# Pool-engine constants, unit diagonals and row numbers rearranged so that Q7 cores do not meet on SBUF partitions

A Trainium2 kernel in raw Bass, reviewed for correctness before it was run.

## The reference

~~~python
import numpy as np
import jax
import jax.numpy as jnp
def _softmax(x, axis=-1):
    return jax.nn.softmax(x, axis=axis)
def _gelu(x):
    return jax.nn.gelu(x, approximate=True)
def _silu(x):
    return jax.nn.silu(x)
def _sigmoid(x):
    return jax.nn.sigmoid(x)
def _layernorm(x, axis=-1, eps=1e-05):
    m = jnp.mean(x, axis=axis, keepdims=True)
    v = jnp.var(x, axis=axis, keepdims=True)
    return (x - m) / jnp.sqrt(v + eps)
def _scatter_add(tgt, idx, src, axis=0):
    return tgt.at[idx].add(src)
def _segment_sum(src, seg, n):
    return jax.ops.segment_sum(src, seg, n)
kernel_name = 'mk_seq_preln_d2_jaxref_r8_344705'
def setup_inputs(seed: int=0):
    np.random.seed(seed)
    _w = jnp.asarray
    def _L0_attn_setup():
        import jax, jax.numpy as jnp
        import numpy as np
        B, T, D = (2, 512, 128)
        H, HD = (16, 64)
        KV = H * HD
        def _l2norm(t, eps=1e-06):
            return t * jax.lax.rsqrt(jnp.sum(t * t, axis=-1, keepdims=True) + eps)
        key = jax.random.key(seed)
        ks = jax.random.split(key, 6)
        sc = lambda k, shape, s: jax.random.normal(k, shape, jnp.float32) * s
        return {'x': sc(ks[0], (B, T, D), 1.0), 'W_in': sc(ks[1], (D, 4 * KV), D ** (-0.5)), 'W_ba': sc(ks[2], (D, 2 * H), D ** (-0.5)), 'conv_w': sc(ks[3], (3 * KV, 1, 4), 0.5), 'dt_bias': jnp.ones((H,), jnp.float32), 'A_log': jnp.log(jax.random.uniform(ks[4], (H,), jnp.float32, 0.001, 16.0)), 'norm_w': jnp.ones((HD,), jnp.float32), 'W_o': sc(ks[5], (KV, D), KV ** (-0.5))}
    _L0_attn_in = _L0_attn_setup()
    def _L0_ffn_setup():
        import jax, jax.numpy as jnp
        import numpy as np
        H = 128
        I = 256
        E = 8
        B, S = (2, 128)
        def _swiglu(x, wg, wu, wd):
            return jax.nn.silu(x @ wg) * (x @ wu) @ wd
        key = jax.random.key(seed)
        ks = jax.random.split(key, 8)
        sc_h = 1.0 / np.sqrt(H)
        sc_i = 1.0 / np.sqrt(I)
        return {'hidden_states': jax.random.normal(ks[0], (B, S, H), jnp.float32), 'gate_w': jax.random.normal(ks[1], (H, E), jnp.float32) * sc_h, 'sh_gate': jax.random.normal(ks[2], (H, I), jnp.float32) * sc_h, 'sh_up': jax.random.normal(ks[3], (H, I), jnp.float32) * sc_h, 'sh_down': jax.random.normal(ks[4], (I, H), jnp.float32) * sc_i, 'rt_gate': jax.random.normal(ks[5], (E, H, I), jnp.float32) * sc_h, 'rt_up': jax.random.normal(ks[6], (E, H, I), jnp.float32) * sc_h, 'rt_down': jax.random.normal(ks[7], (E, I, H), jnp.float32) * sc_i}
    _L0_ffn_in = _L0_ffn_setup()
    def _L1_attn_setup():
        import jax, jax.numpy as jnp
        import numpy as np
        B, L, D, H, W = (2, 128, 128, 16, 64)
        DH = D // H
        key = jax.random.key(seed)
        ks = jax.random.split(key, 7)
        scale = 0.02
        return {'x': jax.random.normal(ks[0], (B, L, D), dtype=jnp.float32), 'Wq': jax.random.normal(ks[1], (D, D), dtype=jnp.float32) * scale, 'Wk': jax.random.normal(ks[2], (D, D), dtype=jnp.float32) * scale, 'Wv': jax.random.normal(ks[3], (D, D), dtype=jnp.float32) * scale, 'Wo': jax.random.normal(ks[4], (D, D), dtype=jnp.float32) * scale, 'last_k_init': jax.random.normal(ks[5], (W - 1, H, DH), dtype=jnp.float32), 'last_v_init': jax.random.normal(ks[6], (W - 1, H, DH), dtype=jnp.float32)}
    _L1_attn_in = _L1_attn_setup()
    def _L1_ffn_setup():
        import jax, jax.numpy as jnp
        import numpy as np
        D = 128
        H = 16
        DK = D // H
        E = 8
        DFF = 4 * D
        TOPK = 2
        EPS = 1e-05
        def _layernorm(x, g, b):
            m = jnp.mean(x, axis=-1, keepdims=True)
            v = jnp.mean(jnp.square(x - m), axis=-1, keepdims=True)
            return (x - m) * jax.lax.rsqrt(v + EPS) * g + b
        key = jax.random.key(seed)
        ks = jax.random.split(key, 16)
        s_in = 1.0 / np.sqrt(D)
        s_ff = 1.0 / np.sqrt(DFF)
        return {'x': jax.random.normal(ks[0], (2, 256, D), dtype=jnp.float32), 'ln1_g': jnp.ones((D,), jnp.float32), 'ln1_b': jnp.zeros((D,), jnp.float32), 'w_qkv': jax.random.normal(ks[1], (D, 3 * D), jnp.float32) * s_in, 'b_qkv': jnp.zeros((3 * D,), jnp.float32), 'w_o': jax.random.normal(ks[2], (D, D), jnp.float32) * s_in, 'b_o': jnp.zeros((D,), jnp.float32), 'ln2_g': jnp.ones((D,), jnp.float32), 'ln2_b': jnp.zeros((D,), jnp.float32), 'gate_w': jax.random.normal(ks[3], (D, E), jnp.float32) * s_in, 'gate_b': jnp.zeros((E,), jnp.float32), 'W1': jax.random.normal(ks[4], (E, D, DFF), jnp.float32) * s_in, 'b1': jnp.zeros((E, DFF), jnp.float32), 'W2': jax.random.normal(ks[5], (E, DFF, D), jnp.float32) * s_ff, 'b2': jnp.zeros((E, D), jnp.float32)}
    _L1_ffn_in = _L1_ffn_setup()
    _d = {'L0_attn_x': _L0_attn_in['x'], 'L0_attn_W_in': _L0_attn_in['W_in'], 'L0_attn_W_ba': _L0_attn_in['W_ba'], 'L0_attn_conv_w': _L0_attn_in['conv_w'], 'L0_attn_dt_bias': _L0_attn_in['dt_bias'], 'L0_attn_A_log': _L0_attn_in['A_log'], 'L0_attn_norm_w': _L0_attn_in['norm_w'], 'L0_attn_W_o': _L0_attn_in['W_o'], 'L0_ffn_gate_w': _L0_ffn_in['gate_w'], 'L0_ffn_sh_gate': _L0_ffn_in['sh_gate'], 'L0_ffn_sh_up': _L0_ffn_in['sh_up'], 'L0_ffn_sh_down': _L0_ffn_in['sh_down'], 'L0_ffn_rt_gate': _L0_ffn_in['rt_gate'], 'L0_ffn_rt_up': _L0_ffn_in['rt_up'], 'L0_ffn_rt_down': _L0_ffn_in['rt_down'], 'L1_attn_Wq': _L1_attn_in['Wq'], 'L1_attn_Wk': _L1_attn_in['Wk'], 'L1_attn_Wv': _L1_attn_in['Wv'], 'L1_attn_Wo': _L1_attn_in['Wo'], 'L1_attn_last_k_init': _L1_attn_in['last_k_init'], 'L1_attn_last_v_init': _L1_attn_in['last_v_init'], 'L1_ffn_ln1_g': _L1_ffn_in['ln1_g'], 'L1_ffn_ln1_b': _L1_ffn_in['ln1_b'], 'L1_ffn_w_qkv': _L1_ffn_in['w_qkv'], 'L1_ffn_b_qkv': _L1_ffn_in['b_qkv'], 'L1_ffn_w_o': _L1_ffn_in['w_o'], 'L1_ffn_b_o': _L1_ffn_in['b_o'], 'L1_ffn_ln2_g': _L1_ffn_in['ln2_g'], 'L1_ffn_ln2_b': _L1_ffn_in['ln2_b'], 'L1_ffn_gate_w': _L1_ffn_in['gate_w'], 'L1_ffn_gate_b': _L1_ffn_in['gate_b'], 'L1_ffn_W1': _L1_ffn_in['W1'], 'L1_ffn_b1': _L1_ffn_in['b1'], 'L1_ffn_W2': _L1_ffn_in['W2'], 'L1_ffn_b2': _L1_ffn_in['b2']}
    _x0 = _d['L0_attn_x']
    _d['L0_attn_x'] = jax.random.normal(jax.random.fold_in(jax.random.key(seed), 1), (32, 256, 128), dtype=_x0.dtype)
    del _x0
    return _d
def reference(L0_attn_x, L0_attn_W_in, L0_attn_W_ba, L0_attn_conv_w, L0_attn_dt_bias, L0_attn_A_log, L0_attn_norm_w, L0_attn_W_o, L0_ffn_gate_w, L0_ffn_sh_gate, L0_ffn_sh_up, L0_ffn_sh_down, L0_ffn_rt_gate, L0_ffn_rt_up, L0_ffn_rt_down, L1_attn_Wq, L1_attn_Wk, L1_attn_Wv, L1_attn_Wo, L1_attn_last_k_init, L1_attn_last_v_init, L1_ffn_ln1_g, L1_ffn_ln1_b, L1_ffn_w_qkv, L1_ffn_b_qkv, L1_ffn_w_o, L1_ffn_b_o, L1_ffn_ln2_g, L1_ffn_ln2_b, L1_ffn_gate_w, L1_ffn_gate_b, L1_ffn_W1, L1_ffn_b1, L1_ffn_W2, L1_ffn_b2):
    def _L0_attn_ref(x, W_in, W_ba, conv_w, dt_bias, A_log, norm_w, W_o):
        import jax, jax.numpy as jnp
        import numpy as np
        B, T, D = (2, 512, 128)
        H, HD = (16, 64)
        KV = H * HD
        def _l2norm(t, eps=1e-06):
            return t * jax.lax.rsqrt(jnp.sum(t * t, axis=-1, keepdims=True) + eps)
        Bb, Tt, _ = x.shape
        qkvz = x @ W_in
        q, k, v, z = jnp.split(qkvz, 4, axis=-1)
        b, a = jnp.split(x @ W_ba, 2, axis=-1)
        qkv = jnp.concatenate([q, k, v], axis=-1).transpose(0, 2, 1)
        qkv = jax.lax.conv_general_dilated(qkv, conv_w, window_strides=(1,), padding=[(3, 0)], feature_group_count=3 * KV, dimension_numbers=('NCH', 'OIH', 'NCH'))
        qkv = jax.nn.silu(qkv).transpose(0, 2, 1)
        q, k, v = jnp.split(qkv, 3, axis=-1)
        rs = lambda t: t.reshape(Bb, Tt, H, HD)
        q, k, v, z = (rs(q), rs(k), rs(v), rs(z))
        beta = jax.nn.sigmoid(b)
        A = jnp.exp(jnp.maximum(A_log, -2.3))
        g = -A * jax.nn.softplus(a + dt_bias)
        q = _l2norm(q) * HD ** (-0.5)
        k = _l2norm(k)
        tm = lambda t: jnp.swapaxes(t, 0, 1)
        def step(S, inp):
            qt, kt, vt, gt, bt = inp
            S = S * jnp.exp(gt)[..., None, None]
            pred = jnp.einsum('bhk,bhkv->bhv', kt, S)
            S = S + jnp.einsum('bhk,bhv->bhkv', kt, (vt - pred) * bt[..., None])
            o = jnp.einsum('bhk,bhkv->bhv', qt, S)
            return (S, o)
        S0 = jnp.zeros((Bb, H, HD, HD), jnp.float32)
        _, y = jax.lax.scan(step, S0, (tm(q), tm(k), tm(v), tm(g), tm(beta)))
        y = jnp.swapaxes(y, 0, 1)
        y = y * jax.lax.rsqrt(jnp.mean(y * y, axis=-1, keepdims=True) + 1e-06)
        y = norm_w * y * jax.nn.silu(z)
        return y.reshape(Bb, Tt, KV) @ W_o
    def _L0_ffn_ref(hidden_states, gate_w, sh_gate, sh_up, sh_down, rt_gate, rt_up, rt_down):
        import jax, jax.numpy as jnp
        import numpy as np
        H = 128
        I = 256
        E = 8
        B, S = (2, 128)
        def _swiglu(x, wg, wu, wd):
            return jax.nn.silu(x @ wg) * (x @ wu) @ wd
        b, s, h = hidden_states.shape
        x = hidden_states.reshape(-1, h)
        logits = x @ gate_w
        top_val = jnp.max(logits, axis=-1, keepdims=True)
        top_id = jnp.argmax(logits, axis=-1)
        score = jax.nn.sigmoid(top_val)
        xs = x * score
        g = jnp.einsum('th,ehi->eti', xs, rt_gate)
        u = jnp.einsum('th,ehi->eti', xs, rt_up)
        act = jax.nn.silu(g) * u
        y = jnp.einsum('eti,eih->eth', act, rt_down)
        onehot = jax.nn.one_hot(top_id, E, dtype=x.dtype)
        routed = jnp.einsum('eth,te->th', y, onehot)
        shared = _swiglu(x, sh_gate, sh_up, sh_down)
        return (shared + routed).reshape(b, s, h)
    def _L1_attn_ref(x, Wq, Wk, Wv, Wo, last_k_init, last_v_init):
        import jax, jax.numpy as jnp
        import numpy as np
        B, L, D, H, W = (2, 128, 128, 16, 64)
        DH = D // H
        b, l, d = x.shape
        w1, h, dh = last_k_init.shape
        w = w1 + 1
        q = (x @ Wq.T).reshape(b, l, h, dh)
        k = (x @ Wk.T).reshape(b, l, h, dh)
        v = (x @ Wv.T).reshape(b, l, h, dh)
        last_k = jnp.broadcast_to(last_k_init[None], (b, w1, h, dh))
        last_v = jnp.broadcast_to(last_v_init[None], (b, w1, h, dh))
        k_pad = jnp.concatenate([last_k, k], axis=1)
        v_pad = jnp.concatenate([last_v, v], axis=1)
        idx = jnp.arange(l)[:, None] + jnp.arange(w)[None, :]
        k_win = k_pad[:, idx]
        v_win = v_pad[:, idx]
        scores = jnp.einsum('blhd,blwhd->blwh', q, k_win) * dh ** (-0.5)
        attn = jax.nn.softmax(scores, axis=2)
        out = jnp.einsum('blwh,blwhd->blhd', attn, v_win).reshape(b, l, d)
        return out @ Wo.T
    def _L1_ffn_ref(x, ln1_g, ln1_b, w_qkv, b_qkv, w_o, b_o, ln2_g, ln2_b, gate_w, gate_b, W1, b1, W2, b2):
        import jax, jax.numpy as jnp
        import numpy as np
        D = 128
        H = 16
        DK = D // H
        E = 8
        DFF = 4 * D
        TOPK = 2
        EPS = 1e-05
        def _layernorm(x, g, b):
            m = jnp.mean(x, axis=-1, keepdims=True)
            v = jnp.mean(jnp.square(x - m), axis=-1, keepdims=True)
            return (x - m) * jax.lax.rsqrt(v + EPS) * g + b
        B, S, _ = x.shape
        h = _layernorm(x, ln1_g, ln1_b)
        qkv = h @ w_qkv + b_qkv
        q, k, v = jnp.split(qkv, 3, axis=-1)
        q = q.reshape(B, S, H, DK)
        k = k.reshape(B, S, H, DK)
        v = v.reshape(B, S, H, DK)
        scores = jnp.einsum('bqhd,bkhd->bhqk', q, k) / np.sqrt(DK)
        attn = jax.nn.softmax(scores, axis=-1)
        o = jnp.einsum('bhqk,bkhd->bqhd', attn, v).reshape(B, S, D)
        x = x + o @ w_o + b_o
        h = _layernorm(x, ln2_g, ln2_b).reshape(B * S, D)
        logits = h @ gate_w + gate_b
        topv, topi = jax.lax.top_k(logits, TOPK)
        gw = jax.nn.softmax(topv, axis=-1)
        ew = jnp.sum(jax.nn.one_hot(topi, E, dtype=h.dtype) * gw[..., None], axis=1)
        hid = jax.nn.relu(jnp.einsum('td,edf->etf', h, W1) + b1[:, None, :])
        out_e = jnp.einsum('etf,efd->etd', hid, W2) + b2[:, None, :]
        moe = jnp.einsum('etd,te->td', out_e, ew)
        return x + moe.reshape(B, S, D)
    x = L0_attn_x
    x = x + _L0_attn_ref(_layernorm(x, axis=-1), L0_attn_W_in, L0_attn_W_ba, L0_attn_conv_w, L0_attn_dt_bias, L0_attn_A_log, L0_attn_norm_w, L0_attn_W_o)
    x = x + _L0_ffn_ref(_layernorm(x, axis=-1), L0_ffn_gate_w, L0_ffn_sh_gate, L0_ffn_sh_up, L0_ffn_sh_down, L0_ffn_rt_gate, L0_ffn_rt_up, L0_ffn_rt_down)
    x = x + _L1_attn_ref(_layernorm(x, axis=-1), L1_attn_Wq, L1_attn_Wk, L1_attn_Wv, L1_attn_Wo, L1_attn_last_k_init, L1_attn_last_v_init)
    x = x + _L1_ffn_ref(_layernorm(x, axis=-1), L1_ffn_ln1_g, L1_ffn_ln1_b, L1_ffn_w_qkv, L1_ffn_b_qkv, L1_ffn_w_o, L1_ffn_b_o, L1_ffn_ln2_g, L1_ffn_ln2_b, L1_ffn_gate_w, L1_ffn_gate_b, L1_ffn_W1, L1_ffn_b1, L1_ffn_W2, L1_ffn_b2)
    return x
_drawn_inputs = setup_inputs
def setup_inputs(seed=0):
    import zlib
    import numpy as np
    out = dict(_drawn_inputs(seed))
    spreads = {'L0_attn_dt_bias': (1.0, 0.2),
     'L0_attn_norm_w': (1.0, 0.2),
     'L1_ffn_ln1_g': (1.0, 0.2),
     'L1_ffn_ln1_b': (0.0, 0.1),
     'L1_ffn_b_qkv': (0.0, 0.1),
     'L1_ffn_b_o': (0.0, 0.1),
     'L1_ffn_ln2_g': (1.0, 0.2),
     'L1_ffn_ln2_b': (0.0, 0.1),
     'L1_ffn_gate_b': (0.0, 0.1),
     'L1_ffn_b1': (0.0, 0.35),
     'L1_ffn_b2': (0.0, 0.329)}
    factors = {'L1_attn_Wq': 8.0,
     'L1_attn_Wk': 8.0,
     'L1_attn_Wv': 4.578,
     'L1_attn_Wo': 3.684,
     'L1_attn_last_k_init': 8.0,
     'L1_attn_last_v_init': 4.234}
    for name, (base, spread) in spreads.items():
        noise = np.random.default_rng([zlib.crc32(name.encode()), seed]).standard_normal(out[name].shape)
        drawn = base * np.exp(spread * noise) if base else spread * noise
        out[name] = jnp.asarray(drawn.astype(out[name].dtype))
    for name, factor in factors.items():
        out[name] = (out[name] * factor).astype(out[name].dtype)
    return out
~~~

## The kernel before

This version failed with a data race:

~~~text
RaceCondition: Serialization hazard (Pool instruction with Q7 core 4 writing SBUF partitions 64-79 then Pool instruction with Q7 core 0 writing SBUF partitions 64-79): the earlier instruction is Pool instruction #49 and engine Pool is only synchronized with Pool instructions through #47 when the current instruction issues; two Q7 cores both reading, or both writing, the same 16 SBUF partitions at the same time can corrupt data and hang the Pool engine (seen on trn2 hardware). Make the Pool engine wait for the earlier instruction's completion before it issues the current one.
Earlier instruction:
I-344 :  PL Memset out=[dt.float32@gate_lower_set:[[128, 128], [1, 128]]] mode=Const constant=1065353216  update:S[gate_pstep]++1
Current instruction:
I-347 :  PL Memset out=[dt.float32@gate_total_set+16384:[[256, 64], [1, 128]]] mode=Const constant=0 
~~~

Parts that the change does not touch are left out, as marked.

~~~python
from contextlib import ExitStack
import concourse.bass as bass
from concourse import mybir
from concourse.alu_op_type import AluOpType as ALU
F32 = mybir.dt.float32
BF16 = mybir.dt.bfloat16
ACT = mybir.ActivationFunctionType
AX = mybir.AxisListType.X
P = 128
TPB = 2
NB = 2
BS = P // NB
STEPS = NB * TPB
BIG = 1.0e30
class Signal:
    def __init__(self, ctx, nc, name, per):
        self.sem = ctx.enter_context(nc.semaphore(name))
        self.per = per
    def at(self, turn, n):
        assert n > -self.per, (self.per, n)
        return turn * self.per + (self.per + n)
class Ring:
# ... lines 23 to 46 left out
def start_signals(engine, *signals):
    for s in signals:
        engine.sem_inc(s.sem, s.per)
def lone_wait(engine, sem, value, passed):
    engine.wait_ge(sem, value)
    engine.sem_inc(passed, 1)
def constants(nc, sb):
# ... lines 54 to 57 left out
    with ExitStack() as ctx:
        step = ctx.enter_context(nc.semaphore("const_step"))
        block = ctx.enter_context(nc.Block())
        @block.gpsimd
        def _(pool):
# ... lines 63 to 66 left out
            for m in (c["ident"], c["identb"]):
                pool.affine_select(out=m[:, :], in_=m[:, :], compare_op=ALU.not_equal, fill=1.0, base=0,
                                   pattern=[[-1, P]], channel_multiplier=1).then_inc(step, 1)
            pool.wait_ge(step, 5)
    return c
def loading(ctx, nc, pairs, tag):
    done = ctx.enter_context(nc.semaphore(f"loaded_{tag}"))
# ... lines 74 to 78 left out
def norm_stats(nc, c, x_sb, mr, tiles, eps, tag, twice=None, arrive=None, take=None, sync=None, pool_first=None,
# ... lines 80 to 83 left out
    with ExitStack() as ctx:
        st = ctx.enter_context(nc.sbuf_tensor(f"stats_{tag}", [P, tiles, 6], F32))
        t = ctx.enter_context(nc.sbuf_tensor(f"stats_parts_{tag}", [P, 5, tiles], F32))
        var = later or ctx.enter_context(nc.sbuf_tensor(f"variance_{tag}", [P, 2, tiles], F32))
        if take:
            back, choices = take
            got = ctx.enter_context(nc.sbuf_tensor("taken_" + tag, [P, choices, tiles, P], F32))
        arrived = [ctx.enter_context(nc.semaphore(f"arrived_{tag}{i}")) for i in range(parts if arrive or take else 0)]
        added = ctx.enter_context(nc.semaphore(f"added_{tag}"))
        counted = ctx.enter_context(nc.semaphore(f"counted_{tag}"))
        step = ctx.enter_context(nc.semaphore(f"stats_step_{tag}"))
        var_ready = ctx.enter_context(nc.semaphore(f"var_ready_{tag}"))
        powered = ctx.enter_context(nc.semaphore(f"powered_{tag}"))
# ... lines 97 to 121 left out
        def _(dve):
# ... lines 123 to 125 left out
            for i in range(parts):
                T = slice(i * n, (i + 1) * n)
# ... lines 128 to 138 left out
                T = slice((i - 1) * n, (i + 1) * n)
# ... lines 140 to 164 left out
        def _(pool):
# ... lines 166 to 168 left out
            for i in range(1 if later else 2):
                T = slice(0, 2 * TPB) if later else slice(i * half, (i + 1) * half)
# ... lines 171 to 178 left out
PAIRS = H0 // 2
KV = H0 * D0
TAPS = 4
LEVELS = 6
HB = 4
NHB = H0 // HB
HALF_H = H0 // 2
SUMS_AT = BS
BIAS_AT = SUMS_AT + 3 * NB
ROWS = BIAS_AT + 3 * H0
LOADS = 4
def delta_weights(ctx, nc, W_in, conv_w, wc):
    parts = 4
    n = 2 * KV // parts
    win = ctx.enter_context(nc.sbuf_tensor("win_stage", [P, 2, n], F32))
    cw = ctx.enter_context(nc.sbuf_tensor("cw_stage", [P, 2, n, TAPS], F32))
    loaded = [ctx.enter_context(nc.semaphore(f"cw_loaded{i}")) for i in range(2)]
    used = ctx.enter_context(nc.semaphore("cw_used"))
    halved = ctx.enter_context(nc.semaphore("win_halved"))
# ... lines 198 to 223 left out
def delta_gates(nc, c, w, x_all, mr, gates, decay_rows, tiles, beside):
# ... lines 225 to 227 left out
    with ExitStack() as ctx:
        def sb(name, shape, dt=F32):
            return ctx.enter_context(nc.sbuf_tensor(name, shape, dt))
# ... lines 231 to 241 left out
        G = sb("gate_sums", [P, cols])
# ... lines 243 to 246 left out
        kept = ctx.enter_context(nc.semaphore("gate_kept"))
        turned_sums = ctx.enter_context(nc.semaphore("gate_turned_sums"))
        tb = [ctx.enter_context(nc.psum_tensor(f"gate_tb{i}", [P, per, P], F32)) for i in range(2)]
        bb = [ctx.enter_context(nc.psum_tensor(f"gate_bb{i}", [P, 512], F32)) for i in range(2)]
        gs = [ctx.enter_context(nc.psum_tensor(f"gate_gs{i}", [P, 512], F32)) for i in range(4)]
        loads = ctx.enter_context(nc.semaphore("gate_loads"))
# ... lines 253 to 257 left out
        dstep = ctx.enter_context(nc.semaphore("gate_dstep"))
        astep = ctx.enter_context(nc.semaphore("gate_astep"))
        pstep = ctx.enter_context(nc.semaphore("gate_pstep"))
        sums = ctx.enter_context(nc.semaphore("gate_sums"))
# ... lines 262 to 265 left out
        D_LOGS, D_BETA, D_SUMS = 9, 6, 9
        D_BIAS = D_SUMS + 2 * nh
        D_PARTS = D_BIAS + 4 * nh
        D_ALL = D_PARTS + 4 * nh
        A_BETA, A_GATES = 5, 5 + 2 * nh
# ... lines 271 to 290 left out
                sp.dma_start(bias_rows[i, 0:tiles, :, :].rearrange("(k t) h n -> (t h) k n", t=P // H0),
                             three[:, 1, i, :].rearrange("p (k n) -> p k n", n=P)).then_inc(kept, 16)
            sp.wait_ge(kept, (6 * NB + 6) * 16)
            beside[1](sp)
        @block.gpsimd
        def _(pool):
            pool.memset(ups[:, :], 1.0).then_inc(pstep, 1)
            pool.memset(low[:, :], 1.0).then_inc(pstep, 1)
            pool.memset(none[:, :], 0.0).then_inc(pstep, 1)
            for s in range(NB):
                for r in range(NB):
                    pool.memset(total[r * BS:(r + 1) * BS, s, :], float(r == s))
            pool.wait_ge(pstep, 3)
            pool.affine_select(out=ups[:, :], in_=ups[:, :], compare_op=ALU.is_ge, fill=0.0, base=0,
                               pattern=[[1, P]], channel_multiplier=-1).then_inc(pstep, 1)
            pool.affine_select(out=low[:, :], in_=low[:, :], compare_op=ALU.is_gt, fill=0.0, base=0,
                               pattern=[[-1, P]], channel_multiplier=1).then_inc(pstep, 1)
            pool.wait_ge(pstep, 5)
            for s in range(NB):
                own = slice(s * BS, (s + 1) * BS)
                pool.affine_select(out=ups[:, own], in_=ups[:, own], compare_op=ALU.is_ge, fill=0.0, base=-s * BS,
                                   pattern=[[0, BS]], channel_multiplier=1).then_inc(pstep, 1)
                pool.affine_select(out=low[:, own], in_=low[:, own], compare_op=ALU.is_gt, fill=0.0, base=(s + 1) * BS,
                                   pattern=[[0, BS]], channel_multiplier=-1).then_inc(pstep, 1)
            pool.wait_ge(pstep, 5 + 2 * NB)
            for s in range(NB):
# ... lines 317 to 323 left out
        def _(pe):
# ... lines 325 to 349 left out
            g_all = logs[:, :, :].rearrange(flat)
            def turned(i, of):
                for k in range(half // P):
                    mm = pe.transpose(bb[i][:, k * P:(k + 1) * P], of[:, i * half + k * P:i * half + (k + 1) * P],
# ... lines 354 to 375 left out
        def _(act):
# ... lines 377 to 397 left out
            for i in range(nh):
                act.wait_ge(sums, 2 * i + 2)
                T = slice(i * half // H0, (i + 1) * half // H0)
# ... lines 401 to 403 left out
            for s in range(NB):
                for i in range(nh):
                    act.wait_ge(sums, 2 * nh + s * nh + i + 1)
                    T = slice(i * half // H0, (i + 1) * half // H0)
# ... lines 408 to 416 left out
        def _(dve):
# ... lines 418 to 463 left out
            for of in range(2):
                for i in range(nh):
                    dve.wait_ge(turned_sums, (of + 1) * nh + i + 1)
                    at = slice(i * half, (i + 1) * half)
                    rest = tmp[:, of, :, :].rearrange(flat)[:, at]
                    dve.tensor_copy(three[:, of, 0, at], bb[i][:, 0:half]).then_inc(dstep, 1)
                    dve.wait_ge(dstep, n + 1)
                    dve.tensor_tensor(rest, bb[i][:, 0:half], three[:, of, 0, at], ALU.subtract).then_inc(dstep, 1)
                    dve.wait_ge(dstep, n + 2)
                    dve.tensor_copy(three[:, of, 1, at], rest).then_inc(dstep, 1)
                    dve.wait_ge(dstep, n + 3)
                    dve.tensor_tensor(three[:, of, 2, at], rest, three[:, of, 1, at], ALU.subtract).then_inc(dstep, 1)
                    n += 4
            dve.wait_ge(astep, A_GATES)
# ... lines 478 to 480 left out
def level_masks(ctx, nc, c):
    HALF = P // 2
    m0, compact = c["mask0"], c["masks"]
    m = ctx.enter_context(nc.sbuf_tensor("masks_whole", [P, LEVELS, P], BF16))
    step = ctx.enter_context(nc.semaphore("mask_step"))
    def gpsimd(pool):
# ... lines 487 to 489 left out
        for l in range(LEVELS):
# ... lines 491 to 495 left out
            pool.affine_select(out=v, in_=v, compare_op=ALU.is_ge, fill=0.0, base=-s,
                               pattern=[[-2 * s, n2], [0, 2 * s]][n2 == 1:], channel_multiplier=1).then_inc(step, 1)
            pool.wait_ge(step, n + 2)
            pool.affine_select(out=v, in_=v, compare_op=ALU.is_ge, fill=0.0, base=2 * s - 1,
                               pattern=[[2 * s, n2], [0, 2 * s]][n2 == 1:], channel_multiplier=-1).then_inc(step, 1)
            pool.wait_ge(step, n + 3)
            pool.affine_select(out=m[:, l, :], in_=m[:, l, :], compare_op=ALU.not_equal, fill=1.0, base=0,
                               pattern=[[-1, P]], channel_multiplier=1).then_inc(step, 1)
            n += 4
        pool.wait_ge(step, n)
# ... lines 506 to 512 left out
def decay_constants(ctx, nc, c):
    weights, moving = c["rows_w"], c["rows_m"]
    step = ctx.enter_context(nc.semaphore("decay_constants"))
    def gpsimd(pool):
# ... lines 517 to 520 left out
        for t in range(TPB):
            v = weights[0:BS, t, :].rearrange("p (s j) -> p s j", s=NB)
            pool.affine_select(out=v, in_=v, compare_op=ALU.not_equal, fill=1.0, base=0, pattern=[[0, NB], [-1, BS]],
                               channel_multiplier=1).then_inc(step, 1)
            v = moving[0:BS, t, :].rearrange("p (h i) -> p h i", h=H0)
            pool.affine_select(out=v, in_=v, compare_op=ALU.is_ge, fill=-BIG, base=0, pattern=[[0, H0], [1, BS]],
                               channel_multiplier=-1).then_inc(step, 1)
            n += 2
        for i in range(3):
            pool.wait_ge(step, n)
            for t in range(TPB):
                for s in range(NB):
                    v = weights[0:ROWS, t, s * BS:(s + 1) * BS]
                    pool.affine_select(out=v, in_=v, compare_op=ALU.not_equal, fill=1.0, base=-(SUMS_AT + i * NB + s),
                                       pattern=[[0, BS]], channel_multiplier=1).then_inc(step, 1)
                v = moving[0:ROWS, t, :].rearrange("p (h i) -> p h i", h=H0)
                pool.affine_select(out=v, in_=v, compare_op=ALU.not_equal, fill=1.0, base=-(BIAS_AT + i * H0),
                                   pattern=[[-1, H0], [0, BS]], channel_multiplier=1).then_inc(step, 1)
            n += TPB * (NB + 1)
        pool.wait_ge(step, n)
# ... lines 541 to 577 left out
def delta_attention(nc, c, w, x_all, mr, gates, decay_rows, turns, sendings):
    U = STEPS
    N = turns * U
    HALF = P // 2
# ... lines 582 to 594 left out
    QP = [f"qp.{i}" for i in range(PAIRS // 2)]
    ACT_D = ["ex.0", "ex.1", "k.0", "k.1"] + QP + ["y.0", "y.1"]
    DVE_D = [f"kq.{i}" for i in range(4)] + ["out"]
    KK = ["k0", "k1"]
    TAIL = ["y.0", "y.1"]
    with ExitStack() as ctx:
        def sb(name, shape, dt=F32):
            return ctx.enter_context(nc.sbuf_tensor(name, shape, dt))
# ... lines 603 to 605 left out
        LEAD = TAPS - 1
# ... lines 607 to 626 left out
        TT = [sb(f"TT{t}", [P, H0, P], BF16) for t in range(TPB)]
        X = sb("X", [P, H0, D0])
# ... lines 629 to 631 left out
        T = sb("T", [P, H0, P], BF16)
# ... lines 633 to 636 left out
        S = sb("S", [P, NB, PAIRS, D0])
        bank = [ctx.enter_context(nc.psum_tensor(f"bank{i}", [P, 512], F32)) for i in range(8)]
# ... lines 639 to 673 left out
        zeroed = ctx.enter_context(nc.semaphore("zeroed"))
        none_before = ctx.enter_context(nc.semaphore("none_before"))
        pool_passed = ctx.enter_context(nc.semaphore("pool_passed"))
        sp_passed = ctx.enter_context(nc.semaphore("sp_passed"))
        pe_passed = ctx.enter_context(nc.semaphore("pe_passed"))
        block = ctx.enter_context(nc.Block())
        def rows(hh):
            return slice(hh % 2 * D0, hh % 2 * D0 + D0)
        def of(s):
            return slice(s * BS, (s + 1) * BS)
        def windows(m):
# ... lines 685 to 701 left out
        def _(sp):
# ... lines 703 to 714 left out
            with sp.Fori(0, turns) as b:
                for t in range(U):
                    lone_wait(sp, actb.full.sem, actb.full.at(b, actb.uses.at(t - 1, "ex.1")), sp_passed)
                    load(bass.ds(b * U + t + TPB, 1), t % TPB)
                    for s, level in zip(sendings, (1, 4)):
                        lone_wait(sp, actb.full.sem, actb.full.at(b, actb.uses.at(t, f"t.{level}.0")), sp_passed)
                        blank_tile(sp, s, bass.ds(b * U + t, 1))
            for t in range(TPB):
# ... lines 723 to 726 left out
        def _(pe):
# ... lines 728 to 780 left out
            def project_out(b, t):
# ... lines 782 to 786 left out
                mm.then_inc(dveb.full.sem, 1)
            def decay(b, t, hb):
                if hb == 0:
                    pe.wait_ge(*rows_of(b, t))
                bk = actb.fill(pe, b, f"ex.{hb}")
                pe.matmul(bk[:, :], weights[0:ROWS, (t + 1) % TPB, :], sums[0:ROWS, (t + 1) % TPB, hb * 512:(hb + 1) * 512],
                          start=True, stop=True).then_inc(actb.full.sem, 1)
            def products(b, hb):
                banks = dveb.fill(pe, b, f"kq.{2 * hb}", banks=2)
                pe.sem_inc(pe_passed, 1)
# ... lines 797 to 824 left out
            def level_zero(b, t, g):
                pe.wait_ge(mb_ready.sem, mb_ready.at(b, NHB * t + NB * (g // 2 + 1)))
                bk = dveb.fill(pe, b, f"a.0.{g}")
                for i in range(HB):
# ... lines 829 to 886 left out
            def solve(b, t, step, half):
# ... lines 888 to 893 left out
                if step == "r1":
                    actb.was_done(pe, b, t, f"x.{half}")
                    pe.wait_ge(m_ready.sem, m_ready.at(b, NHB * t))
                    own_heads(b, f"r1.{half}", half, k_part)
                    return
# ... lines 899 to 1003 left out
        def _(act):
# ... lines 1005 to 1057 left out
            def decayed(b, t):
                def decay(hb):
                    bk = actb.empty(act, b, f"ex.{hb}")
                    if t >= 0:
                        dveb.was_done(act, b, t - 1, f"kq.{2 * hb + 1}")
                    nc.scalar.activation(ex[:, hb * HALF_H:(hb + 1) * HALF_H, :],
                                         bk[:, :].rearrange("p (h n) -> p h n", n=BS), ACT.Exp).then_inc(actb.done.sem, 1)
                def to_bf16(hb):
                    own = slice(hb * HALF_H, (hb + 1) * HALF_H)
                    act.wait_ge(m_ready.sem, m_ready.at(b, NHB * (t + 1) + NB * (hb + 1)))
                    for s in range(NB):
                        nc.scalar.activation(mTb[of(s), own, of(s)], kqe[1 - t % 2][of(s), own, 0, :], ACT.Copy
# ... lines 1070 to 1148 left out
        def _(pool):
# ... lines 1150 to 1160 left out
            def chain(b, ins):
                small[0] += 1
                ins.then_inc(pstep.sem, 1)
                lone_wait(pool, pstep.sem, pstep.at(b, small[0]), pool_passed)
            def convolve(b, f):
                if f:
                    lone_wait(pool, q_ready.sem, q_ready.at(b, f), pool_passed)
                    lone_wait(pool, actb.done.sem, actb.done.at(b, actb.uses.at(f - 2, QP[-1])), pool_passed)
                else:
                    pool.wait_ge(actb.done.sem, actb.done.at(b, 1 + len(QP)))
# ... lines 1171 to 1186 left out
            def rsqrt_k(b, f):
                lone_wait(pool, ss_k.sem, ss_k.at(b, f + 1), pool_passed)
                chain(b, pool.tensor_scalar(rs[:, f % TPB, 1, :], ss[:, 1, :], 4e-6, None, ALU.add))
                pool.tensor_tensor(rs[:, f % TPB, 1, :], rs[:, f % TPB, 1, :], c["halves"][:, 0:H0], ALU.pow
                                   ).then_inc(rs_ready.sem, 1)
            def keep_q(b, t):
                lone_wait(pool, dveb.done.sem, dveb.done.at(b, dveb.uses.at(t, "sqt") if t >= 0 else 2), pool_passed)
                pool.tensor_scalar(rs[:, (t + 1) % TPB, 0, :], ss[:, 0, :], 1e-6 * D0, 1e-6 * D0 * 4e-6, ALU.mult, ALU.add
                                   ).then_inc(q_kept.sem, 1)
# ... lines 1196 to 1200 left out
            def norm_o(b, t):
                lone_wait(pool, ss_o.sem, ss_o.at(b, tail(t)), pool_passed)
                chain(b, pool.tensor_scalar(fs[:, 0, :], ss[:, 2, :], 1.0 / D0, None, ALU.mult))
                chain(b, pool.tensor_tensor(fs[:, 1, :], fs[:, 0, :], rs[:, 1 - t % 2, 0, :], ALU.add))
                pool.tensor_tensor(fs[:, 2, :], fs[:, 1, :], c["halves"][:, 0:H0], ALU.pow).then_inc(f_ready.sem, 1)
            def unit_diagonal(b, t, hb):
                lone_wait(pool, dveb.done.sem, dveb.done.at(b, dveb.uses.at(t, f"kq.{2 * hb + 1}")), pool_passed)
                for s in range(NB):
                    v = kqe[1 - t % 2][of(s), hb * HALF_H:(hb + 1) * HALF_H, 0, :]
                    pool.affine_select(out=v, in_=v, compare_op=ALU.not_equal, fill=1.0, base=0,
                                       pattern=[[0, HALF_H], [-1, BS]], channel_multiplier=1).then_inc(m_ready.sem, 1)
            def state_past(b, t):
                lone_wait(pool, dveb.full.sem, dveb.full.at(b, dveb.uses.at(t, "qs.1")), pool_passed)
                if t == U - 1:
                    pool.memset(S[:, :, :, :], 0.0).then_inc(S_ready.sem, 1)
                else:
# ... lines 1217 to 1219 left out
            def decayed(b, t):
                gate_o(b, t)
                if t != U - 2:
                    f = bass.ds(b * U + t + 1, 1) if t >= 0 else slice(0, 1)
                    if t > 0:
                        lone_wait(pool, dveb.full.sem, dveb.full.at(b, dveb.uses.at(t, "s.1")), pool_passed)
                    pool.wait_ge(k_ready.sem, k_ready.at(b, t + 2))
                    pool.tensor_tensor(kd[(t + 1) % 2][:, :, :], k2[:, :, :],
# ... lines 1228 to 1238 left out
            with pool.Fori(0, turns) as b:
                for t in range(U):
                    convolve(b, t + 1)
                    rsqrt_k(b, t + 1)
                    lone_wait(pool, proj.full.sem, proj.full.at(b, proj.uses.at(t, "z1")), pool_passed)
                    pool.tensor_copy(hTz, shifted[t % 2][:, LEAD, :]).then_inc(kept_ready.sem, 1)
                    decayed(b, t)
# ... lines 1246 to 1249 left out
        def _(dve):
# ... lines 1251 to 1344 left out
            dve.memset(TT[1][:, :, :], 0.0)
            dve.memset(kqe[1][:, :, :, :], 0.0).then_inc(none_before, 1)
            dve.wait_ge(zeroed, 2)
            for ch in KK:
# ... lines 1349 to 1356 left out
            with dve.Fori(0, turns) as b:
                for t in range(U):
# ... lines 1359 to 1399 left out
                    if t > 0:
                        E = bass.ds(b * U + t, 1)
# ... lines 1402 to 1430 left out
E = 8
GT = 4
ROW = P + 4
ID, WEIGHT = P, P + 1
SPARE = 3
RING = 8
SEQ = TPB * P
U32, I32 = mybir.dt.uint32, mybir.dt.int32
class Sending:
    def __init__(self, ctx, nc, tag, tiles, choices):
# ... lines 1441 to 1447 left out
        self.blanked = ctx.enter_context(nc.semaphore("blanked_" + tag))
        self.rows = nc.dram_tensor("sent_" + tag, [E * self.span + self.empty * P, ROW], F32, kind="Internal").ap()
        self.blank = nc.dram_tensor("blank_" + tag, [(E + self.empty) * P, ROW], F32, kind="Internal").ap()
        self.back = nc.dram_tensor("back_" + tag, [self.unread + (E + self.empty + 1) * P, P], F32,
                                   kind="Internal").ap()
def blank_rows(ctx, nc, sendings):
    most = max(E + s.empty for s in sendings)
    blank = ctx.enter_context(nc.sbuf_tensor("blank_rows", [P, len(sendings), most, ROW], F32))
    number = ctx.enter_context(nc.sbuf_tensor("blank_numbers", [P, len(sendings), most], I32))
    step = ctx.enter_context(nc.semaphore("blank_step"))
    stored = ctx.enter_context(nc.semaphore("blank_stored"))
    n = len(sendings)
    def gpsimd(pool):
        pool.memset(blank[:, :, :, :], 0.0).then_inc(step, 1)
        for i, s in enumerate(sendings):
            pool.iota(number[:, i, :], [[P, most]], base=s.unread, channel_multiplier=1).then_inc(step, 1)
        pool.wait_ge(step, 1 + n)
        pool.tensor_copy(blank[:, :, :, ID].bitcast(I32), number[:, :, :]).then_inc(step, 1)
# ... lines 1466 to 1479 left out
def sending_constants(ctx, nc, sb, tag, tiles, choices, slots, beside=False):
# ... lines 1481 to 1486 left out
    whole = ctx.enter_context(nc.sbuf_tensor("whole_" + tag, [P, slots], I32))
    step = ctx.enter_context(nc.semaphore("sending_" + tag))
    def pool_first(pool):
        if beside:
            for s in range(NB):
                pool.iota(ids[s * BS:(s + 1) * BS, 0, :], [[NB * SEQ, tiles // STEPS], [BS, STEPS]], base=s * SEQ,
                          channel_multiplier=1).then_inc(step, 1)
        else:
            pool.iota(ids[:, :, :].rearrange("p c t -> p (c t)"), [[P, choices * tiles]], base=0, channel_multiplier=1
                      ).then_inc(step, 1)
        pool.iota(whole[:, :], [[1, slots]], base=0, channel_multiplier=0).then_inc(step, 1)
        for e in range(E):
            pool.memset(first[:, e:e + 1], float(e * tiles * P)).then_inc(step, 1)
            pool.memset(desc[:, e:e + 1], float(E - e)).then_inc(step, 1)
        pool.memset(before[:, :], 1.0).then_inc(step, 1)
        pool.memset(every[:, :], 1.0).then_inc(step, 1)
        made = 2 * E + 3 + (NB if beside else 1)
        pool.wait_ge(step, made)
        pool.affine_select(out=before[:, :], in_=before[:, :], compare_op=ALU.is_gt, fill=0.0, base=0,
                           pattern=[[1, P]], channel_multiplier=-1).then_inc(step, 1)
        pool.tensor_copy(number[:, :], whole[:, :]).then_inc(step, 1)
        pool.wait_ge(step, made + 2)
    return (ids, number, first, before, every), desc, pool_first
def tile_table(nc, tag, k, end, table, slots, tiles):
    ids, number, first, before, every = k
    with ExitStack() as ctx:
        def sb(name, shape):
            return ctx.enter_context(nc.sbuf_tensor(f"{name}_{tag}", shape, F32))
# ... lines 1515 to 1520 left out
        step = ctx.enter_context(nc.semaphore("table_step_" + tag))
# ... lines 1522 to 1548 left out
def take_back(nc, tag, back, x_sb, choices, tiles, to):
    parts = 8
    n = tiles // parts
    with ExitStack() as ctx:
        got = ctx.enter_context(nc.sbuf_tensor("taken_" + tag, [P, choices, tiles, P], F32))
        landed = [ctx.enter_context(nc.semaphore(f"taken_{tag}{i}")) for i in range(parts)]
        added = ctx.enter_context(nc.semaphore("added_" + tag))
        stored = ctx.enter_context(nc.semaphore("stored_" + tag))
# ... lines 1557 to 1593 left out
def experts_stage(nc, c, x_all, rows_all, a, tiles, sending):
    groups = tiles // GT
    I = a["L0_ffn_rt_gate"].shape[2]
    CT = I // P
    W = 2 * I
    rows, back, slots = sending.rows, sending.back, sending.slots
    x_sb = x_all[:, 1:tiles + 1, :]
    with ExitStack() as ctx:
        def sb(name, shape, dt=F32):
            return ctx.enter_context(nc.sbuf_tensor(name, shape, dt))
# ... lines 1604 to 1625 left out
def shared_and_send(nc, c, x_all, mr, desc, k, wsh, wd, gw, end, tiles, rows, back, blanked, landed):
    ids, number, first, before, every = k
    G = 2
    groups = tiles // GT
    CT = wd.shape[2]
    with ExitStack() as ctx:
        def sb(name, shape, dt=F32):
            return ctx.enter_context(nc.sbuf_tensor(name, shape, dt))
# ... lines 1634 to 1648 left out
        bank = [ctx.enter_context(nc.psum_tensor(f"bank2_{i}", [P, 512], F32)) for i in range(8)]
# ... lines 1650 to 1663 left out
        passed = ctx.enter_context(nc.semaphore("pool_passed2"))
        zeroed = ctx.enter_context(nc.semaphore("zeroed2"))
        cleared = ctx.enter_context(nc.semaphore("cleared2"))
# ... lines 1667 to 1723 left out
        def _(pool):
# ... lines 1725 to 1729 left out
            with pool.Fori(0, groups // G) as b:
                for g in range(G):
                    lone_wait(pool, landed[g].sem, landed[g].at(b, 0), passed)
                    pool.tensor_copy(sent[:, g, :, ID].bitcast(I32), ids[:, 0, bass.ds((b * G + g) * GT, GT)]
                                     ).then_inc(numbered.sem, 1)
                    lone_wait(pool, numbered.sem, numbered.at(b, g + 1), passed)
                    lone_wait(pool, pos_ready.sem, pos_ready.at(b, g + 1), passed)
                    for i in range(GT):
                        pool.indirect_dma_start(rows, bass.IndirectOffsetOnAxis(pos[:, g, i:i + 1], 0),
                                                sent[:, g, i, :], None).then_inc(landed[g].sem, 16)
            for g in range(G):
                lone_wait(pool, landed[g].sem, 16 * GT * (groups // G + 1), passed)
        @block.vector
        def _(dve):
# ... lines 1744 to 1817 left out
def expert_tiles(nc, c, wgu, wd, table, slots, tiles, rows, back, landed, moves):
    CT = wd.shape[2]
    with ExitStack() as ctx:
        def sb(name, shape, dt=F32):
            return ctx.enter_context(nc.sbuf_tensor(name, shape, dt))
# ... lines 1823 to 1831 left out
        bank = [ctx.enter_context(nc.psum_tensor(f"bank2t_{i}", [P, 512], F32)) for i in range(8)]
# ... lines 1833 to 1839 left out
        passed = ctx.enter_context(nc.semaphore("sp_passed2"))
        pool_passed = ctx.enter_context(nc.semaphore("pool_passed2t"))
        moved = ctx.enter_context(nc.semaphore("moved2t"))
# ... lines 1843 to 1850 left out
        def _(sp):
            start_signals(sp, *loaded)
            def load(b, i):
                at = bass.ds(b * RING + i, 1) if b is not None else slice(i, i + 1)
                row = sp.value_load(table[0:1, 0, at], min_val=0, max_val=rows.shape[0] - P)
                if b is not None:
                    lone_wait(sp, landed[i % RING].sem, landed[i % RING].at(b, 16 * (i // RING)), passed)
                sp.dma_start(xin[:, i % RING, :], rows[bass.ds(row, P), :]).then_inc(loaded[i % RING].sem, 16)
            for i in range(SPARE):
# ... lines 1860 to 1956 left out
        def _(pool):
            first_landing(pool, landed, 1, back, c["ident"][0:1, 0:ROW - P])
            with pool.Fori(0, bodies) as b:
                for i in range(RING):
                    lone_wait(pool, dn.done.sem, dn.done.at(b, i + 1), pool_passed)
                    pool.indirect_dma_start(back, bass.IndirectOffsetOnAxis(xin[:, i, ID:ID + 1].bitcast(U32), 0),
                                            y[:, i, :], None).then_inc(landed[i].sem, 16)
# ... lines 1964 to 1967 left out
def moe_stage(nc, c, mid_all, x_all, a, tiles, sending, to):
    F = a["L1_ffn_W1"].shape[2]
    FT = F // P
    rows, back, slots = sending.rows, sending.back, sending.slots
    with ExitStack() as ctx:
        def sb(name, shape, dt=F32):
            return ctx.enter_context(nc.sbuf_tensor(name, shape, dt))
# ... lines 1975 to 2001 left out
def send_to_two(nc, c, mid_all, x_all, mr, desc, k, gw, gb, lnw, b2, end, tiles, rows, back, blanked, landed):
    ids, number, first, before, every = k
    G = 2
    groups = tiles // GT
    with ExitStack() as ctx:
        def sb(name, shape, dt=F32):
            return ctx.enter_context(nc.sbuf_tensor(name, shape, dt))
# ... lines 2009 to 2025 left out
        bank = [ctx.enter_context(nc.psum_tensor(f"bank5_{i}", [P, 512], F32)) for i in range(8)]
# ... lines 2027 to 2038 left out
        passed = ctx.enter_context(nc.semaphore("pool_passed5"))
        act_passed = ctx.enter_context(nc.semaphore("act_passed5"))
        zeroed = ctx.enter_context(nc.semaphore("zeroed5"))
        cleared = ctx.enter_context(nc.semaphore("cleared5"))
# ... lines 2043 to 2078 left out
        def _(act):
# ... lines 2080 to 2085 left out
            with act.Fori(0, groups // G) as b:
                for g in range(G):
# ... lines 2088 to 2092 left out
                    turned(b)
                    lone_wait(act, landed[g].sem, landed[g].at(b, 0), act_passed)
                    act.wait_ge(h_ready.sem, h_ready.at(b, GT * (g + 1)))
                    for ch in range(2):
# ... lines 2097 to 2099 left out
        def _(pool):
# ... lines 2101 to 2105 left out
            with pool.Fori(0, groups // G) as b:
                for g in range(G):
                    lone_wait(pool, landed[g].sem, landed[g].at(b, 0), passed)
                    pool.tensor_copy(sent[:, g, :, :, ID].bitcast(I32), ids[:, :, bass.ds((b * G + g) * GT, GT)]
                                     ).then_inc(numbered.sem, 1)
                    lone_wait(pool, numbered.sem, numbered.at(b, g + 1), passed)
                    lone_wait(pool, sent_ready.sem, sent_ready.at(b, g + 1), passed)
                    lone_wait(pool, pos_ready.sem, pos_ready.at(b, g + 1), passed)
                    for ch in range(2):
                        for i in range(GT):
                            pool.indirect_dma_start(rows, bass.IndirectOffsetOnAxis(pos[:, g, ch, i:i + 1], 0),
                                                    sent[:, g, ch, i, :], None).then_inc(landed[g].sem, 16)
            for g in range(G):
                lone_wait(pool, landed[g].sem, 16 * 2 * GT * (groups // G + 1), passed)
        @block.vector
        def _(dve):
# ... lines 2122 to 2188 left out
def weighted_tiles(nc, c, w1, w2, b1, lnw, table, slots, rows, back, landed):
    FT = b1.shape[2]
    with ExitStack() as ctx:
        def sb(name, shape, dt=F32):
            return ctx.enter_context(nc.sbuf_tensor(name, shape, dt))
# ... lines 2194 to 2200 left out
        bank = [ctx.enter_context(nc.psum_tensor(f"bank5t_{i}", [P, 512], F32)) for i in range(8)]
# ... lines 2202 to 2206 left out
        passed = ctx.enter_context(nc.semaphore("sp_passed5"))
        pool_passed = ctx.enter_context(nc.semaphore("pool_passed5t"))
# ... lines 2209 to 2214 left out
        def _(sp):
            start_signals(sp, *loaded)
            def load(b, i):
                at = bass.ds(b * RING + i, 1) if b is not None else slice(i, i + 1)
                row = sp.value_load(table[0:1, 0, at], min_val=0, max_val=rows.shape[0] - P)
                if b is not None:
                    lone_wait(sp, landed[i % RING].sem, landed[i % RING].at(b, 16 * (i // RING)), passed)
                sp.dma_start(xin[:, i % RING, :], rows[bass.ds(row, P), :]).then_inc(loaded[i % RING].sem, 16)
            for i in range(SPARE):
# ... lines 2224 to 2318 left out
DH = P // H1
WIN = 64
GROUPS = 4
SLOTS = H1 // GROUPS
SETS = 2
GROUP = P // GROUPS
TOP_ROW = 2 * DH
BEHIND = 2 * TPB
# ... lines 2327 to 2332 left out
def attention_constants(nc, c, ctx, tag, w, window, loads, wq, wk, qb, va, kT, band, bandT, zeros, ones):
    def sb(name, shape, dt=F32):
        return ctx.enter_context(nc.sbuf_tensor(f"{name}_{tag}", shape, dt))
    LEAD = WIN - 1
# ... lines 2337 to 2340 left out
    bank, wbank, obank = (ctx.enter_context(nc.psum_tensor(f"{n}_bank_{tag}", [P, 512], F32))
                          for n in ("spread", "turned", "out"))
    first_in, rest_in, blank, zeroed, spread_ready, cols_ready, turned, neg_ready, astep = (
        ctx.enter_context(nc.semaphore(f"att_{n}_{tag}")) for n in
        ("first_in", "rest_in", "blank", "zeroed", "spread_ready", "cols_ready", "turned", "neg_ready", "astep"))
    pstep = ctx.enter_context(nc.semaphore(f"att_pool_{tag}"))
# ... lines 2347 to 2356 left out
    def gpsimd(pool):
# ... lines 2358 to 2369 left out
        if window:
            K = 2 * WIN - 1
# ... lines 2372 to 2444 left out
def attention_stage(nc, c, x_all, mid, w, loads, tiles, tag, window, take=None):
    turns = tiles // TPB
    bodies = turns // 2
    U = 2 * TPB
    LEAD = WIN - 1 if window else 0
    KEYS = 2 * WIN - 1 if window else P
    SCALE = DH ** -0.5
    SF, TF = (4, 4) if window else (8, 8)
    VB = 4 if window else 2
    with ExitStack() as ctx:
        def sb(name, shape, dt=F32):
            return ctx.enter_context(nc.sbuf_tensor(f"{name}_{tag}", shape, dt))
# ... lines 2457 to 2489 left out
        bank = [ctx.enter_context(nc.psum_tensor(f"bank_{tag}_{i}", [P, 512], F32)) for i in range(8)]
# ... lines 2491 to 2498 left out
        dve_passed = ctx.enter_context(nc.semaphore("dve_passed_" + tag))
# ... lines 2500 to 2754 left out
        def _(dve):
            start_signals(dve, sc.done, dv.done, h_ready, rc_ready, *(() if mid is None else (mid_ready,)))
            def norm_h(b, turn, n):
                if n is not None:
                    dve.wait_ge(am.full.sem, am.full.at(b, n))
                for t in range(TPB):
                    T = bass.ds(b * U + turn * TPB + t, 1)
# ... lines 2762 to 2805 left out
            def add_out(b, u, n):
                T = bass.ds(b * U + u, 1)
# ... lines 2808 to 2848 left out
def window_stage(nc, c, x_all, a, tiles, take):
    with ExitStack() as ctx:
        def sb(name, shape):
            return ctx.enter_context(nc.sbuf_tensor(name, shape, F32))
# ... lines 2853 to 2865 left out
def full_stage(nc, c, x_all, mid_all, a, tiles):
    with ExitStack() as ctx:
        def sb(name, shape):
            return ctx.enter_context(nc.sbuf_tensor(name, shape, F32))
# ... lines 2870 to 2888 left out
def load_turned(nc, c, pairs, tag):
    n = len(pairs)
    with ExitStack() as ctx:
        rows = ctx.enter_context(nc.sbuf_tensor(f"rows_{tag}", [P, n, P], F32))
        bank = [ctx.enter_context(nc.psum_tensor(f"turn_{tag}{i}", [P, 512], F32)) for i in range(n)]
        loaded, turned, copied = (ctx.enter_context(nc.semaphore(f"{s}_{tag}")) for s in ("got", "turned", "copied"))
# ... lines 2895 to 2911 left out
def delta_stage(nc, c, x_all, a, tiles, sendings):
    with ExitStack() as ctx:
        def sb(name, shape, dt=F32):
            return ctx.enter_context(nc.sbuf_tensor(name, shape, dt))
# ... lines 2916 to 2922 left out
        decay_rows = (nc.dram_tensor("decay_sums", [3 * NB, tiles + TPB, H0, BS], BF16, kind="Internal").ap(),
                      nc.dram_tensor("decay_bias", [3, tiles + TPB, H0, P], BF16, kind="Internal").ap())
# ... lines 2925 to 2930 left out
        with ExitStack() as early:
            wba = early.enter_context(nc.sbuf_tensor("wba", [P, 2 * H0], F32))
            nw = early.enter_context(nc.sbuf_tensor("nw", [P, 1], F32))
            scaled = early.enter_context(nc.semaphore("wo_scaled"))
            rest = early.enter_context(nc.semaphore("wo_loaded"))
# ... lines 2936 to 2981 left out
def build_program(nc, a, out):
    x, tiles = a["L0_attn_x"], a["L0_attn_x"].shape[0] * TPB
    with ExitStack() as ctx:
        def sb(name, shape, dt=F32):
            return ctx.enter_context(nc.sbuf_tensor(name, shape, dt))
# ... lines 2987 to 2999 left out
_INS = ['L0_attn_x', 'L0_attn_W_in', 'L0_attn_W_ba', 'L0_attn_conv_w', 'L0_attn_dt_bias', 'L0_attn_A_log',
# ... lines 3001 to 3005 left out
_OUTS = [((32, 256, 128), 'float32')]
def kernel(**inputs):
# ... lines 3008 to 3013 left out
    for name in _INS:
        a = _np.ascontiguousarray(inputs[name])
        arrays[f"in_{name}_dram"] = a
        args[name] = nc.dram_tensor(f"in_{name}_dram", a.shape, _mybir.dt.from_np(a.dtype), kind="ExternalInput").ap()
    shape, dtype = _OUTS[0]
    out = nc.dram_tensor("out_0_dram", shape, _mybir.dt.from_np(_np.dtype(dtype)), kind="ExternalOutput").ap()
# ... lines 3020 to 3023 left out
~~~

## The change

The change removes places where consecutive Pool instructions start at different partitions, so that different Q7 cores serve the same 16 partitions with nothing between them. The gate stage's block-sum mask is built by a full-width memset and two full-width selects instead of four half-height memsets. The unit diagonals of the delta attention are written over all 128 partitions with a shifted base, and a wait on `m_ready` separates the two selects. The half-height `iota` pair that numbers the rows keeps its shape and gets a completion wait after each instruction.

~~~diff
--- before.py
+++ after.py
@@ -293,15 +293,16 @@
             sp.wait_ge(kept, (6 * NB + 6) * 16)
             beside[1](sp)
         @block.gpsimd
         def _(pool):
+            pool.memset(total[:, :, :], 1.0)
             pool.memset(ups[:, :], 1.0).then_inc(pstep, 1)
             pool.memset(low[:, :], 1.0).then_inc(pstep, 1)
             pool.memset(none[:, :], 0.0).then_inc(pstep, 1)
+            pool.wait_ge(pstep, 3)
             for s in range(NB):
-                for r in range(NB):
-                    pool.memset(total[r * BS:(r + 1) * BS, s, :], float(r == s))
-            pool.wait_ge(pstep, 3)
+                pool.affine_select(out=total[:, s, :], in_=total[:, s, :], compare_op=ALU.is_ge, fill=0.0,
+                                   base=-s * BS if s else BS - 1, pattern=[[0, P]], channel_multiplier=1 if s else -1)
             pool.affine_select(out=ups[:, :], in_=ups[:, :], compare_op=ALU.is_ge, fill=0.0, base=0,
                                pattern=[[1, P]], channel_multiplier=-1).then_inc(pstep, 1)
             pool.affine_select(out=low[:, :], in_=low[:, :], compare_op=ALU.is_gt, fill=0.0, base=0,
                                pattern=[[-1, P]], channel_multiplier=1).then_inc(pstep, 1)
@@ -1205,10 +1206,12 @@
                 pool.tensor_tensor(fs[:, 2, :], fs[:, 1, :], c["halves"][:, 0:H0], ALU.pow).then_inc(f_ready.sem, 1)
             def unit_diagonal(b, t, hb):
                 lone_wait(pool, dveb.done.sem, dveb.done.at(b, dveb.uses.at(t, f"kq.{2 * hb + 1}")), pool_passed)
                 for s in range(NB):
-                    v = kqe[1 - t % 2][of(s), hb * HALF_H:(hb + 1) * HALF_H, 0, :]
-                    pool.affine_select(out=v, in_=v, compare_op=ALU.not_equal, fill=1.0, base=0,
+                    v = kqe[1 - t % 2][:, hb * HALF_H:(hb + 1) * HALF_H, 0, :]
+                    if s:
+                        lone_wait(pool, m_ready.sem, m_ready.at(b, NHB * (t + 1) + NB * hb + s), pool_passed)
+                    pool.affine_select(out=v, in_=v, compare_op=ALU.not_equal, fill=1.0, base=-s * BS,
                                        pattern=[[0, HALF_H], [-1, BS]], channel_multiplier=1).then_inc(m_ready.sem, 1)
             def state_past(b, t):
                 lone_wait(pool, dveb.full.sem, dveb.full.at(b, dveb.uses.at(t, "qs.1")), pool_passed)
                 if t == U - 1:
@@ -1490,8 +1493,9 @@
         if beside:
             for s in range(NB):
                 pool.iota(ids[s * BS:(s + 1) * BS, 0, :], [[NB * SEQ, tiles // STEPS], [BS, STEPS]], base=s * SEQ,
                           channel_multiplier=1).then_inc(step, 1)
+                pool.wait_ge(step, s + 1)
         else:
             pool.iota(ids[:, :, :].rearrange("p c t -> p (c t)"), [[P, choices * tiles]], base=0, channel_multiplier=1
                       ).then_inc(step, 1)
         pool.iota(whole[:, :], [[1, slots]], base=0, channel_multiplier=0).then_inc(step, 1)
~~~

## The check

The check is the build for the chip, then a run in the instruction-level simulator with its race detector on. The run must end, and the outputs must be finite and agree with the reference within bounds. The ways it can end:

A. it passes
B. a data race: two accesses to the same memory (SBUF, PSUM or DRAM) that nothing orders, a PSUM bank conflict among them
C. a semaphore race: a wait that different increments can meet, or an increment or clear that is not ordered with a wait and can change what the wait sees
D. deadlock or hang: instructions wait on each other for ever, whether the build finds the cycle, the simulator stops, or the run times out
E. NaN or inf turns up in an output or on the way
F. wrong values: finite, but they differ from the reference by more than the check allows
G. a read of memory that was never written or still holds another tile's data, or an access out of bounds
H. the build refuses the kernel: no space, an operand or instruction that the hardware rules do not allow, or a check of the builder such as low-precision accumulation
I. the chip stops the program with an error

## The review, before the run

**The rule at stake.** The tool message pairs a memset of `gate_lower_set` with one of `gate_total_set`. These are different tensors, so the hazard concerns partitions, not bytes. A Pool instruction starting at partition 64 puts core 0 on partitions 64-79, while a full-height one puts core 4 there. Instructions that start at partition 0 always agree on the core. The Trainium skill's "GPSIMD Engine Reference" says consecutive Pool instructions are no barrier between cores, so a semaphore wait or an explicit drain has to separate them.

**`total`, values.** The memset gives 1.0 everywhere.
- For s=0, base is 63 and the multiplier is -1, so 63-p >= 0 keeps rows 0-63 and zeroes 64-127.
- For s=1, base is -64 and the multiplier is 1, so rows 64-127 are kept.
- This equals the old `float(r == s)`. The conditional `-s * BS if s else BS - 1` parses as needed, and `pattern=[[0, P]]` matches the 128 columns of `total[:, s, :]`.

**`total`, order.** The memset carries no increment, but it is issued before `ups`, `low` and `none`. `pool.wait_ge(pstep, 3)` is met by the `none` memset. The message's wording "synchronized … through #47" counts Pool instructions in order, so the wait also covers the memsets issued before `none`. The two selects touch disjoint columns, both from partition 0. They precede the `ups` select that makes `pstep` 4, and the old memsets also lay between increments 3 and 4. No reader's threshold has to move, and the later waits at 5 and `5 + 2 * NB` still count correctly.

**`unit_diagonal`, values.** The expression is p - 64s - j. For s=0 it is zero at p=j in rows 0-63; for s=1 it is zero at p=64+j. All other elements are rewritten unchanged. The shape stays [rows, 8, 64] and fits the pattern.

**`unit_diagonal`, counts.** Each call makes NB=2 increments, and two calls per step make NHB=4. Before the call for (t, hb) the count is 4(t+1)+2hb above the turn's start, and the s=0 select adds one. The new wait asks for `NHB * (t + 1) + NB * hb + s` with s=1, exactly that value. It agrees with `to_bf16`, which waits for `NB * (hb + 1)`. With t=-1 the value for hb=0 is 1, which also fits. The visible code has only Pool select increments and the usual starting credit, so no deadlock or ambiguous wait appears.

**Wider footprint on `kqe`.** Each select now rewrites both sequences' rows.
- Before: the wait for `kq.{2 * hb + 1}` already stood ahead of both selects.
- After: `to_bf16` and `level_zero` wait for both increments of the half before reading.
- A hidden reader released by the first increment alone would now race; no shown line does that.

**`ids`.** The s=0 `iota` starts at partition 0. The wait for 1 drains it and everything earlier before the s=1 `iota` puts cores 0-3 on rows 64-127. The wait for 2 drains that one before the full-height `whole`. Increments are NB+1+2E+2, equal to `made`, so the later waits hold.

**Other checks.** `decay_constants` uses `0:BS` and `0:ROWS`, both from partition 0. The shown selects on `ups`, `low` and the level masks are full height. `pool_passed` gains increments in the way `lone_wait` already uses it. There is no new allocation, uninitialised read or rounding: the masks are exact 0 and 1 in fp32.

**Least trusted.** The detector stopped early, so Pool code after it has not been tested against this rule. The bodies of the last `for s in range(NB)` in `delta_gates`, the end of `level_masks` and the Pool part of `attention_constants` are not shown. One partition-offset Pool instruction without waits there could give the same error. That the edit reaches two distant sites the message did not name suggests the whole file was searched.

Chances: A 0.64, B 0.25, C 0.02, D 0.03, E 0.01, F 0.02, G 0.01, H 0.02, I 0.00.

Forecast: A

## The result

The version passed the check. It also gave the right result on a Trainium2 chip.

## Why

The message for the earlier version pins down the fault. The current instruction writes `gate_total_set+16384` with a row of 256 elements. 16384 / 256 is 64, so it starts at partition 64, and its constant is 0. That is the old memset for s=0, r=1.

It put core 0 on partitions 64-79 while core 4 could still be writing those partitions for `gate_lower_set`. The two tensors differ; the clash is over partitions.

**`total`.** It is now filled by `pool.memset(total[:, :, :], 1.0)` and cut by two selects, all from partition 0. No Pool instruction shown on it starts at partition 64 any more.
- The memset has no increment of its own. It is issued ahead of the three counted memsets, so `pool.wait_ge(pstep, 3)`, moved ahead of the selects, covers it.
- Placed after `none`, it would not be covered: the count could be 3 with the memset in flight, and the selects read `total` in place (not run).
- The values hold. 63 - p >= 0 keeps rows 0-63 in block 0, and p - 64 >= 0 keeps rows 64-127 in block 1.
- With `base=-s * BS` for both and the multiplier left at 1, block 0 would keep every row (not run).

**`unit_diagonal`.** Each select covers all 128 partitions, with `base=-s * BS`. The expression p - 64s - j is zero only on that sequence's own diagonal, so the other elements come back unchanged.
- The two selects now work in place on the same bytes, where they used disjoint rows before. The added `lone_wait` on `m_ready` orders them.
- A call makes 2 increments and a step makes 4, in two calls. After the s=0 select the count is 4(t+1) + 2hb + 1, which is what `NHB * (t + 1) + NB * hb + s` asks for with s=1. One more would make Pool wait for an increment it had yet to issue: a hang (not run).
- The visible waiters on `m_ready` on other engines ask for whole calls. `to_bf16` uses `NB * (hb + 1)` and the `r1` step uses `NHB * t`. Neither is released between the two selects.

**`ids`.** Here the half-height shape stays, and `pool.wait_ge(step, s + 1)` follows each `iota`. By the stated rule the second wait is needed, and the first is needed if full-height Pool work is still in flight; the code that runs before it is not all shown.
- The first lets any earlier full-height Pool work finish before core 0 takes partitions 64-79.
- The second lets that half finish before the full-height `whole`, where core 4 takes them again.
- A single wait between the halves would leave the second meeting open (not run).
- The increments are unchanged, so `made` still counts right.

**Not settled.** The version passed as a whole, and no run has only one of the three sites changed. The earlier run stopped at `total`, so it does not show that the other two sites would have been reported. Nor does any run show whether the wait between the two selects is needed.

## On a chip

The version gave the right result on a Trainium2 chip, but a race between Q7 cores depends on timing, and one right run there does not show that every timing is safe. That rests on the tool message, which says such overlaps can corrupt data and hang the Pool engine on trn2 hardware, and on the Trainium skill's "GPSIMD Engine Reference", which says a core goes on to its share of the next instruction while others may still be writing.

## The review in hindsight

The forecast was right. Two steps decided it. The rule was read from the message as one about partitions and starting partition, not tensors, and `total` and `ids` were then tested against it; for `unit_diagonal` the review worked through values, counts and readers without stating the starting partition. The counts were worked out with numbers, including the new wait in `unit_diagonal`.

There is one false statement, and one that the printed code does not settle: two of the shown level-mask selects work on `v`, whose definition is left out, so they are not shown to be full height. The review says "`to_bf16` and `level_zero` wait for both increments of the half before reading". Only `to_bf16` waits on `m_ready`; `level_zero` waits on `mb_ready`. Besides Pool's new wait, the other visible waiter on `m_ready` is the `r1` step, with `NHB * t`. That value is a multiple of 4, so it supports the same conclusion, but the review does not mention it.

The 0.25 for a data race rested on Pool code that could not be checked, and the review named that code. In this run the race detector reported nothing there.

## What to carry to other kernels

When Pool instructions start at different partitions, check which Q7 core serves each group of 16 partitions, even if the tensors differ. Where different cores would both read, or both write, one of these groups, check that every instruction starts at partition 0, with the rows selected by base and multiplier, or that a completion wait or an explicit drain stands between the two instructions. When a half-height write in place becomes full-height, check again what orders the writes and whether any reader is released between them. Where a compute instruction has no increment of its own, check that the increment that meets the later wait covers it, as one from a compute instruction issued after it on the same engine does.
